# A change to a kernel

A Trainium2 kernel in raw Bass. Each change is traced through the code before it is run; then its result is given, and at the end why.

## The inputs

From the reference program:

~~~python
kernel_name = 'mk_seq_postln_d1_jaxref_r8_13f5da'
~~~

The reference program's inputs, by name, type and shape:

~~~text
L0_attn_hidden_states: float32 [2, 512, 512]
L0_attn_w_in: float32 [1284, 512]
L0_attn_conv_w: float32 [768, 4]
L0_attn_conv_b: float32 [768]
L0_attn_A_log: float32 [4]
L0_attn_D: float32 [4]
L0_attn_dt_bias: float32 [4]
L0_attn_w_out: float32 [512, 512]
L0_attn_ln1_w: float32 [512]
L0_attn_ln2_w: float32 [512]
L0_attn_gate_w: float32 [1792, 512]
L0_attn_up_w: float32 [1792, 512]
L0_attn_down_w: float32 [512, 1792]
L0_ffn_w_gate: float32 [8, 170, 64]
L0_ffn_w_up: float32 [8, 170, 64]
L0_ffn_w_down: float32 [8, 64, 170]
~~~

## The kernel

This version passes the check below. Parts that the changes do not touch are left out, as marked.

~~~python
from contextlib import ExitStack
import numpy as np
import concourse.bass as bass
from concourse import mybir
F32 = mybir.dt.float32
F32R = mybir.dt.float32r
BF16 = mybir.dt.bfloat16
ALU = mybir.AluOpType
ACT = mybir.ActivationFunctionType
P = 128
BATCH, SEQ, D = 2, 512, 512
TOK = BATCH * SEQ
TILES = TOK // P
CPB = SEQ // P
KT = D // P
HEADS = 4
CONV = 6
TAPS = 4
# ... lines 19 to 24 stand in the diff
OR = P // OCT
OM = -(-OH // OR)
OHP = OM * OR
OCT_N = OCT * OH * OD
IN_BLOCKS = 5
STREAM = IN_BLOCKS + NJ + NJ // 2
SERIES = 7
# ... lines 32 to 52 left out
def build(nc, x_rows, params, w_stream, w_out, oct_raw, out):
    sign = octonion_signs()
    with ExitStack() as ctx:
        def sem(name):
            return ctx.enter_context(nc.semaphore(name))
        def sb(name, shape, dt=F32, scope=ctx):
            return scope.enter_context(nc.sbuf_tensor(name, shape, dt))
        xr = sb("xr", [P, TILES, D])
        AH = sb("AH", [P, KT, TOK], F32R)
        AL = sb("AL", [P, KT, TOK], F32R)
        ident = sb("ident", [P, P])
# ... lines 64 to 66 left out
        veps = sb("veps", [P, 2, 1])
        bn = sb("bn", [P, 2, 6])
        mv = sb("mv", [P, 2, 2])
        rln = sb("rln", [P, 2, 1])
        oscale = sb("oscale", [P, 3])
        oth = sb("oth", [P, 2, 3])
        asum = sb("asum", [P, 3])
        gbuf = sb("gbuf", [P, 2, SEQ])
        late = ExitStack()
        wraw = sb("wraw", [P, 2, 2 * D], F32, late)
        WH = sb("WH", [P, 2, 2 * D], F32R, late)
        WL = sb("WL", [P, 2, 2 * D], F32R, late)
        mix = ExitStack()
        ZT = sb("ZT", [P, KT, TOK], F32, mix)
        XBC = sb("XBC", [P, CONV, TOK], F32, mix)
        par = sb("par", [P, C_END], F32, mix)
# ... lines 83 to 89 stand in the diff
        wdtL = sb("wdtL", [P, KT, HEADS], F32R, mix)
        U = sb("U", [P, P], F32, mix)
        ones = sb("ones", [P, P], F32, mix)
        strict = sb("strict", [P, P], F32, mix)
        onesR = sb("onesR", [P, P], F32R, mix)
        strictR = sb("strictR", [P, P], F32R, mix)
        identB = sb("identB", [P, P], BF16, mix)
        nmask = sb("nmask", [P, P], BF16, mix)
        v = sb("v", [P, TILES, HEADS], F32, mix)
        sp_e = sb("sp_e", [P, TILES, HEADS], F32, mix)
        sp_s = sb("sp_s", [P, TILES, HEADS], F32, mix)
        sp_2 = sb("sp_2", [P, TILES, HEADS], F32, mix)
        sp_p = sb("sp_p", [P, TILES, HEADS], F32, mix)
        dt = sb("dt", [P, TILES, HEADS], F32, mix)
        a = sb("a", [P, TILES, HEADS], F32, mix)
# ... lines 105 to 129 stand in the diff
        mlp.close()
        late.close()
        FH = sb("FH", [P, OM, TOK], F32R)
        FL = sb("FL", [P, OM, TOK], F32R)
        GU = sb("GU", [P, 2, KT, OCT * OHP], F32R)
        DN = sb("DN", [P, OCT, OM, OD], F32R)
        ps = [ctx.enter_context(nc.psum_tensor(f"ps{n}", [P, D], F32)) for n in range(8)]
# ... lines 137 to 140 left out
        w_in = [sem(f"w_in{n}") for n in range(2)]
        wo_in = sem("wo_in")
        oct_in = sem("oct_in")
        table_out = sem("table_out")
        gu_in, dn_in = sem("gu_in"), sem("dn_in")
        y_out = sem("y_out")
        zeroed, masks = sem("zeroed"), sem("masks")
        masks_r = sem("masks_r")
        w_hi, w_lo = sem("w_hi"), sem("w_lo")
        wo_hi, wo_lo = sem("wo_hi"), sem("wo_lo")
        sq1, r1, xn1, tr1, hi1, lo1 = (sem(n) for n in ("sq1", "r1", "xn1", "tr1", "hi1", "lo1"))
        sq2, r2, xn2, tr2, hi2, lo2 = (sem(n) for n in ("sq2", "r2", "xn2", "tr2", "hi2", "lo2"))
        wdt_hi, wdt_lo = sem("wdt_hi"), sem("wdt_lo")
# ... lines 154 to 161 stand in the diff
        gate_ps, up_ps, gate_act, unit = sem("gate_ps"), sem("up_ps"), sem("gate_act"), sem("unit")
        h_hi, h_lo, down_used = sem("h_hi"), sem("h_lo"), sem("down_used")
        acc_ps, res2, ln = sem("acc_ps"), sem("res2"), sem("ln")
        x_new, tr3, hi3, lo3 = sem("x_new"), sem("tr3"), sem("hi3"), sem("lo3")
        fgate_ps, fup_ps, fgate_act, funit, f_hi, f_lo = (
            sem(n) for n in ("fgate_ps", "fup_ps", "fgate_act", "funit", "f_hi", "f_lo"))
        eps_added = [sem("eps_added1"), sem("eps_added2")]
        var_ready, rln_ready = [sem("var3"), sem("var4")], [sem("rln3"), sem("rln4")]
        facc_ps, y_rows = sem("facc_ps"), sem("y_rows")
        cw = par[:, C_CW:C_CB].rearrange("p (c k) -> p c k", k=TAPS)
        ln_row = [par[:, C_LN1:C_LN1 + D], par[:, C_LN2:C_LN2 + D]]
        def f(ap):
            return ap.bitcast(F32)
        def tile(n):
            return slice(n * P, (n + 1) * P)
        def half(n):
            return slice(n * SEQ, (n + 1) * SEQ)
        def heads(ap):
            return ap.unsqueeze(2).broadcast_to([P, HEADS, P])
        def over_heads(ap):
            return ap.unsqueeze(1).broadcast_to([P, HEADS, P])
        IN_UNITS = IN_BLOCKS * 4
        CONV_UNITS = CONV * 2
        def in_unit(u):
            return u // 4, (u // 2) % 2, u % 2
        def n_states(c):
            return sum(1 for e in range(c) if e % CPB < CPB - 1)
        def n_carried(c):
            return sum(1 for e in range(c) if e % CPB)
        SP_ALL = 12 + SERIES
# ... lines 192 to 199 stand in the diff
            return (IN_BLOCKS + e) // 2 + 1
        def wait_w_used(eng, n):
            if n < 0:
                return
            if n < IN_BLOCKS:
                eng.wait_ge(proj, 4 * (n + 1))
            elif n < IN_BLOCKS + NJ:
                eng.wait_ge(up_ps, 2 * (n - IN_BLOCKS + 1))
            else:
                eng.wait_ge(down_used, n - IN_BLOCKS - NJ + 1)
        def hi_of(act, i, ready, done, bank):
            act.wait_ge(ready, i + 1)
            act.activation(AH[:, :, tile(i)], bank[:, :].rearrange("p (t q) -> p t q", t=KT), ACT.Copy
                           ).then_inc(done, 1)
        def lo_of(dve, i, hi, done, bank):
            dve.wait_ge(hi, i + 1)
            dve.tensor_tensor(AL[:, :, tile(i)], bank[:, :].rearrange("p (t q) -> p t q", t=KT),
                              f(AH[:, :, tile(i)]), ALU.subtract).then_inc(done, 1)
        block = ctx.enter_context(nc.Block())
        @block.sync
        def _(sync):
# ... lines 221 to 233 left out
            sync.dma_start(oraw[:, :, :], oct_raw.rearrange("m p n -> p m n")).then_inc(oct_in, 16)
            for n in range(2, IN_BLOCKS):
                load_w(n)
            for e in range(2):
                n = IN_BLOCKS + e
# ... lines 239 to 245 stand in the diff
                sync.dma_start(dn_table[s], t[:, 2, :]).then_inc(table_out, 16)
            for n in range(IN_BLOCKS, IN_BLOCKS + 2):
                sync.wait_ge(wo_lo, n - IN_BLOCKS + 1)
                sync.dma_start(wraw[:, n % 2, :], w_stream[n]
                               ).then_inc(w_in[n % 2], 16)
            sync.wait_ge(lo2, TILES)
# ... lines 252 to 270 left out
        def _(pool):
# ... lines 272 to 288 left out
            def split_w(n):
                pool.wait_ge(w_hi, n + 1)
                pool.tensor_tensor(WL[:, n % 2, :], wraw[:, n % 2, :], f(WH[:, n % 2, :]), ALU.subtract
                                   ).then_inc(w_lo, 1)
            def rstd_of(which, i, sq, r):
                pool.wait_ge(sq, i + 1)
                pool.tensor_tensor(rstd[:, which, i:i + 1], sumsq[:, which, i:i + 1], half_pow[:, 1:2], ALU.add
                                   ).then_inc(eps_added[which], 1)
                pool.wait_ge(eps_added[which], i + 1)
                pool.tensor_tensor(rstd[:, which, i:i + 1], rstd[:, which, i:i + 1], half_pow[:, 0:1], ALU.pow
                                   ).then_inc(r, 1)
            def rln_of(i, ve, re):
                pool.wait_ge(ve, i + 1)
                pool.tensor_tensor(rln[:, i % 2, :], veps[:, i % 2, :], half_pow[:, 0:1], ALU.pow).then_inc(re, 1)
            for i in range(TILES):
# ... lines 304 to 356 stand in the diff
                split_w(n)
            for i in range(TILES):
                rln_of(i, var_ready[0], rln_ready[0])
            for n in range(2 * OM):
                hf, m = divmod(n, OM)
# ... lines 362 to 367 left out
        def _(act):
            def w_hi_of(n):
                act.wait_ge(w_in[n % 2], 16 * w_loads(n))
                wait_w_used(act, n - 2)
                act.activation(WH[:, n % 2, :], wraw[:, n % 2, :], ACT.Copy).then_inc(w_hi, 1)
# ... lines 373 to 393 left out
            def conv_silu(u):
                b, hf, g = in_unit(u)
                act.wait_ge(tap, (TAPS - 1) * (u + 1))
                act.activation(XBC[:, 2 * b + g, half(hf)], pre[:, u % 2, :], ACT.Silu).then_inc(conv_act, 1)
            for u in range(CONV_UNITS):
                if u == 4:
# ... lines 400 to 451 stand in the diff
                if i:
                    act.wait_ge(sq2, i)
                else:
                    act.wait_ge(sq1, TILES)
# ... lines 456 to 481 stand in the diff
            for j in range(1, NJ):
                w_hi_of(IN_BLOCKS + j + 1)
                gate(2 * j, 2 * j)
                gate(2 * j + 1, 2 * j + 1)
# ... lines 486 to 512 left out
        def _(pe):
            def three(out_ap, sH, sL, mH, mL, start, stop):
                pe.matmul(out_ap, sH, mH, start=start, stop=False)
                pe.matmul(out_ap, sH, mL, start=False, stop=False)
                return pe.matmul(out_ap, sL, mH, start=False, stop=stop)
# ... lines 518 to 526 left out
            def in_proj(u):
                b, hf, g = in_unit(u)
                if u % 4 == 0:
                    pe.wait_ge(w_lo, b + 1)
                if b == 0:
                    pe.wait_ge(lo1, CPB * (hf + 1))
                if u >= 6:
                    if u - 6 < CONV_UNITS:
                        pe.wait_ge(tap, (TAPS - 1) * (u - 5))
                    else:
                        pe.wait_ge(z_act, u - 5 - CONV_UNITS)
                for t in range(KT):
                    w = slice((g * KT + t) * P, (g * KT + t + 1) * P)
                    mm = three(ps[u % 6][:, :], WH[:, b % 2, w], WL[:, b % 2, w],
                               AH[:, t, half(hf)], AL[:, t, half(hf)], t == 0, t == KT - 1)
                mm.then_inc(proj, 1)
# ... lines 543 to 547 left out
            turn1(5)
            in_proj(1)
            turn1(6)
            turn1(7)
# ... lines 552 to 589 stand in the diff
                pe.wait_ge(att, c + 1)
# ... lines 591 to 611 stand in the diff
                if i:
# ... lines 613 to 618 stand in the diff
                mm.then_inc(o_ps, 1)
            def turn2(i):
# ... lines 621 to 642 stand in the diff
                        mm = three(ps[2 * pair + g][:, :], WH[:, slot, w], WL[:, slot, w],
                                   AH[:, t, half(hf)], AL[:, t, half(hf)], t == 0, t == KT - 1)
                    mm.then_inc(done, 1)
            for j in range(NJ):
# ... lines 647 to 677 stand in the diff
                turn3(i)
            for n in range(2 * OM):
                hf, m = divmod(n, OM)
                if n == 0:
                    pe.wait_ge(gu_in, 16 * OCT * OCT)
                    pe.wait_ge(lo3, CPB)
# ... lines 684 to 712 left out
        def _(dve):
            def scaled_rows(i, rows, which, r, made):
                dve.wait_ge(r, i + 1)
                if which == 0 and i >= 2:
                    dve.wait_ge(tr1, i - 1)
                if which == 1 and i >= 2:
                    dve.wait_ge(tr2, i - 1)
                dve.scalar_tensor_tensor(out=xn[:, i % 2, :], in0=rows, scalar=rstd[:, which, i:i + 1],
                                         in1=ln_row[which], op0=ALU.mult, op1=ALU.mult).then_inc(made, 1)
# ... lines 722 to 734 left out
            def conv_taps(u):
                b, hf, g = in_unit(u)
                dve.wait_ge(conv0, u + 1)
                for k in range(1, TAPS):
# ... lines 739 to 741 left out
                    dve.scalar_tensor_tensor(out=o, in0=ps[u % 6][:, 0:SEQ - k],
                                             scalar=cw[:, 2 * b + g, TAPS - 1 - k:TAPS - k], in1=o,
                                             op0=ALU.mult, op1=ALU.add).then_inc(tap, 1)
            done = [0]
            def step(ins):
                done[0] += 1
                ins.then_inc(sp, 1)
# ... lines 749 to 755 stand in the diff
                                              op0=ALU.mult, op1=ALU.min))
            def softplus_rest():
                dve.wait_ge(sp_exp, 2)
                step(dve.tensor_scalar(sp_2[:, :, :], sp_e[:, :, :], 2.0, None, ALU.add))
# ... lines 760 to 771 left out
                step(dve.scalar_tensor_tensor(out=a[:, :, :], in0=dt[:, :, :], scalar=-1.0,
                                              in1=negA[:, :].unsqueeze(1).broadcast_to([P, TILES, HEADS]),
                                              op0=ALU.mult, op1=ALU.mult))
                step(dve.tensor_copy(aH[:, :, :], a[:, :, :]))
                step(dve.tensor_tensor(aL[:, :, :], a[:, :, :], f(aH[:, :, :]), ALU.subtract))
# ... lines 777 to 783 stand in the diff
            dve.wait_ge(abs_ps, 1)
            dve.tensor_scalar(oscale[:, :], ps[7][:, 0:3], 1.0 / OCT_N, None, ALU.mult).then_inc(tern, 1)
            dve.wait_ge(tern, 1)
            dve.tensor_scalar(oth[:, 0, :], oscale[:, :], 0.5, None, ALU.mult).then_inc(th, 1)
            dve.tensor_scalar(oth[:, 1, :], oscale[:, :], -0.5, None, ALU.mult).then_inc(th, 1)
            dve.wait_ge(th, 2)
            for n in range(3):
                dve.tensor_scalar(tpos[:, n, :], oraw[:, n, :], oth[:, 0, n:n + 1], None, ALU.is_gt
# ... lines 792 to 815 stand in the diff
                dve.wait_ge(s_ps, n_states(c) + 1)
                if c % CPB == 0:
                    if c:
                        dve.wait_ge(y_ps, c)
                    dve.tensor_copy(S[:, :, :].rearrange("p h q -> p (h q)"), ps[5][:, :]).then_inc(s_new, 1)
                    return
# ... lines 822 to 843 stand in the diff
                    dve.wait_ge(sq2, i - 1)
                    dve.wait_ge(xn2, i - 1)
                    dve.wait_ge(res1, i - 1)
                dve.tensor_tensor(hrow[:, i % 2, :], ps[6][:, :], xr[:, i, :], ALU.add).then_inc(h_rows, 1)
# ... lines 848 to 871 stand in the diff
            lo_of(dve, TILES - 1, hi2, lo2, ps[7])
            for n in range(1, 2 * NJ):
                mlp_unit(n, n)
            for j in range(NJ):
                dve.wait_ge(h_hi, j + 1)
                dve.tensor_tensor(AL[:, j % 4, :], hraw[:, j, :], f(AH[:, j % 4, :]), ALU.subtract
                                  ).then_inc(h_lo, 1)
            links = [0]
            def link(ins):
# ... lines 881 to 902 stand in the diff
                dve.wait_ge(fup_ps, n + 1)
                dve.scalar_tensor_tensor(out=gbuf[:, n % 2, :], in0=ps[2 * (n % 2) + 1][:, :],
                                         scalar=oscale[:, 1:2], in1=gbuf[:, n % 2, :],
                                         op0=ALU.mult, op1=ALU.mult).then_inc(funit, 1)
            for i in range(TILES):
# ... lines 908 to 914 stand in the diff
    import numpy as np
    import concourse.bacc as bacc
    from concourse.bass_utils import run_bass_kernel_spmd as run
    c = np.ascontiguousarray
    x = c(L0_attn_hidden_states).reshape(TOK, D)
    w_in, gate_w, up_w, down_w, w_out = (np.asarray(w) for w in (
# ... lines 921 to 925 left out
    order = [(D, D + P), (D + 2 * P, D + 3 * P), (D + 4 * P, D + 5 * P), (0, P), (2 * P, 3 * P)]
    blocks = [pair(group(w_in, m), group(w_in, n)) for m, n in order]
    blocks += [pair(group(gate_w, j * P), group(up_w, j * P)) for j in range(NJ)]
    down = down_w.T.reshape(NJ // 2, 2, P, D).transpose(0, 2, 1, 3).reshape(NJ // 2, P, 2 * D)
# ... lines 930 to 959 left out
~~~

## The check

Each version is built for the chip and then run in the instruction-level simulator with its race detector on. The run must end, and the outputs must be finite and agree with the reference within bounds. A version can fail by a data race, a semaphore race, a deadlock, NaN or inf, wrong values, a read of memory that it has not written, or a refusal by the build. The simulator fills memory that was never written with NaN and refuses most reads of bytes that still belong to an earlier tile.

## Change 1, to the kernel above

~~~diff
--- before.py
+++ after.py
@@ -19,6 +19,7 @@
 INTER = 1792
 NJ = INTER // P
 EPS = 1e-5
+CARRIED = TILES - BATCH
 OCT = 8
 OD = D // OCT
 OH = 170
@@ -83,7 +84,6 @@
         WOH = sb("WOH", [P, KT, D], F32R, mix)
         WOL = sb("WOL", [P, KT, D], F32R, mix)
         xn = sb("xn", [P, 2, D], F32, mix)
-        hrow = sb("hrow", [P, 2, D], F32, mix)
         pre = sb("pre", [P, 2, SEQ], F32, mix)
         junk = sb("junk", [P, D], F32, mix)
         wdtH = sb("wdtH", [P, KT, HEADS], F32R, mix)
@@ -105,25 +105,24 @@
         aH = sb("aH", [P, TILES, HEADS], F32R, mix)
         aL = sb("aL", [P, TILES, HEADS], F32R, mix)
         negA = sb("negA", [P, HEADS], F32, mix)
-        ssd = ExitStack()
-        RH = sb("RH", [P, 2, HEADS, P], F32R, ssd)
-        RL = sb("RL", [P, 2, HEADS, P], F32R, ssd)
-        LT = sb("LT", [P, HEADS, P], F32, ssd)
-        EC = sb("EC", [P, HEADS, P], F32, ssd)
-        CE = sb("CE", [P, HEADS, P], F32, ssd)
-        XW = sb("XW", [P, HEADS, P], F32, ssd)
-        AT = sb("AT", [P, HEADS, P], F32, ssd)
-        XBr = sb("XBr", [P, 2, P], F32, ssd)
-        S = sb("S", [P, HEADS, P], F32, ssd)
-        wend = sb("wend", [P, HEADS], F32, ssd)
-        yt = sb("yt", [P, HEADS, P], F32, ssd)
-        yg = sb("yg", [P, HEADS, P], F32, ssd)
-        ssd.close()
+        wend = sb("wend", [P, TILES, HEADS], F32, mix)
+        gdec = sb("gdec", [P, CARRIED, HEADS], F32, mix)
+        RH = sb("RH", [P, 2, HEADS, P], F32R, mix)
+        RL = sb("RL", [P, 2, HEADS, P], F32R, mix)
+        first = ExitStack()
+        dtT = sb("dtT", [HEADS, TOK], F32, first)
+        first.close()
+        LT = sb("LT", [P, TILES, HEADS, P], F32, mix)
+        EC = sb("EC", [P, CARRIED, HEADS, P], F32, mix)
         ter = ExitStack()
         oraw = sb("oraw", [P, 3, OHP * 4], F32, ter)
         tpos = sb("tpos", [P, 3, OHP * 4], F32, ter)
-        tneg = sb("tneg", [P, 3, OHP * 4], F32, ter)
         ter.close()
+        hrow = sb("hrow", [P, 2, D], F32, mix)
+        XW = sb("XW", [P, 2, HEADS, P], F32, mix)
+        XBr = sb("XBr", [P, 2, 2, P], F32, mix)
+        S = sb("S", [P, HEADS, P], F32, mix)
+        yg = sb("yg", [P, 2, HEADS, P], F32, mix)
         mix.close()
         mlp = ExitStack()
         hraw = sb("hraw", [P, NJ, TOK], F32, mlp)
@@ -154,8 +153,9 @@
         proj, conv0, tap, conv_act, z_act = (sem(n) for n in ("proj", "conv0", "tap", "conv_act", "z_act"))
         dt_ps, sp_exp, sp = sem("dt_ps"), sem("sp_exp"), sem("sp")
         abs_sum, abs_ps, tern, th = sem("abs_sum"), sem("abs_ps"), sem("tern"), sem("th")
-        r_made, decay_ps, xb_ps, cb_ps = sem("r_made"), sem("decay_ps"), sem("xb_ps"), sem("cb_ps")
-        decay_exp, xb_rows, att, w_end = sem("decay_exp"), sem("xb_rows"), sem("att"), sem("w_end")
+        dtT_ps, dtT_in = sem("dtT_ps"), sem("dtT_in")
+        r_made, lt_ps, ec_ps, xb_ps, cb_ps = (sem(n) for n in ("r_made", "lt_ps", "ec_ps", "xb_ps", "cb_ps"))
+        lt_exp, ec_exp, xb_rows, att, ends = (sem(n) for n in ("lt_exp", "ec_exp", "xb_rows", "att", "ends"))
         ce_made, xw_made, y_ps, s_ps, s_new = (sem(n) for n in ("ce_made", "xw_made", "y_ps", "s_ps", "s_new"))
         y_skip, y_gate, y_hi, y_lo = sem("y_skip"), sem("y_gate"), sem("y_hi"), sem("y_lo")
         o_ps, h_rows, res1 = sem("o_ps"), sem("h_rows"), sem("res1")
@@ -192,8 +192,6 @@
         def residual(pool, c):
             pool.wait_ge(h_rows, c + 1)
             pool.tensor_tensor(xr[:, c, :], xr[:, c, :], hrow[:, c % 2, :], ALU.add).then_inc(res1, 1)
-        def absj():
-            return pre[:, :, :].rearrange("p a q -> p (a q)")[:, 0:OHP * 4]
         def w_loads(n):
             return n // 2 + 1 + (1 if n >= IN_BLOCKS else 0)
         def wo_loads(e):
@@ -239,7 +237,7 @@
                 sync.wait_ge(w_lo, n - 1)
                 sync.dma_start(wraw[:, n % 2, :], w_out[e]).then_inc(w_in[n % 2], 16)
             sync.wait_ge(tern, 3)
-            for s, t in enumerate((tpos, tneg)):
+            for s, t in enumerate((tpos, oraw)):
                 for g in range(2):
                     sync.dma_start(gu_table[s, :, :, g, :], t[:, g, :].rearrange("p (j o) -> p j o", j=4)
                                    ).then_inc(table_out, 16)
@@ -304,53 +302,59 @@
                 rstd_of(0, i, sq1, r1)
                 if i == 2:
                     split_w(0)
-            for n in range(1, IN_BLOCKS):
-                split_w(n)
+            split_w(1)
+            def r_of(c):
+                if c >= 2:
+                    pool.wait_ge(lt_ps, c - 1)
+                    pool.wait_ge(ec_ps, max(1, n_carried(c - 1)))
+                pool.tensor_tensor(RH[:, c % 2], over_heads(U[:, :]), heads(f(aH[:, c, :])), ALU.mult
+                                   ).then_inc(r_made, 1)
+                pool.tensor_tensor(RL[:, c % 2], over_heads(U[:, :]), heads(f(aL[:, c, :])), ALU.mult
+                                   ).then_inc(r_made, 1)
+            def state_inputs(c):
+                if c % CPB:
+                    n = n_carried(c)
+                    pool.tensor_tensor(EC[:, n], XBC[:, 2:CONV, tile(c)], EC[:, n], ALU.mult
+                                       ).then_inc(ce_made, 1)
+                if c % CPB < CPB - 1:
+                    pool.wait_ge(xb_rows, c + 1)
+                    if c >= 2:
+                        pool.wait_ge(s_ps, n_states(c - 1))
+                    pool.tensor_tensor(XW[:, c % 2], over_heads(XBr[:, c % 2, 0, :]), heads(wend[:, c, :]),
+                                       ALU.mult).then_inc(xw_made, 1)
+            pool.wait_ge(sp, SP_ALL)
+            pool.wait_ge(masks, 5)
+            for c in range(2):
+                r_of(c)
+            split_w(2)
+            for c in range(2, CPB):
+                r_of(c)
+            split_w(3)
+            for c in range(CPB, CPB + 2):
+                r_of(c)
+            split_w(4)
+            for c in range(CPB + 2, TILES):
+                r_of(c)
             for e in range(2):
                 pool.wait_ge(wo_hi, e + 1)
                 pool.tensor_tensor(WOL[:, 2 * e:2 * e + 2, :].rearrange("p t n -> p (t n)"),
                                    wraw[:, (IN_BLOCKS + e) % 2, :],
                                    f(WOH[:, 2 * e:2 * e + 2, :].rearrange("p t n -> p (t n)")), ALU.subtract
                                    ).then_inc(wo_lo, 1)
-            def r_of(c):
-                if c >= 2:
-                    pool.wait_ge(decay_ps, c - 1)
-                pool.tensor_tensor(RH[:, c % 2], over_heads(U[:, :]), heads(f(aH[:, c, :])), ALU.mult
-                                   ).then_inc(r_made, 1)
-                pool.tensor_tensor(RL[:, c % 2], over_heads(U[:, :]), heads(f(aL[:, c, :])), ALU.mult
-                                   ).then_inc(r_made, 1)
-            def state_inputs(c):
-                pool.wait_ge(decay_exp, 2 * (c + 1))
-                if c % CPB:
-                    if c > 1:
-                        pool.wait_ge(y_ps, c)
-                    pool.tensor_tensor(CE[:, :, :], XBC[:, 2:CONV, tile(c)], EC[:, :, :], ALU.mult
-                                       ).then_inc(ce_made, 1)
-                if c % CPB < CPB - 1:
-                    pool.wait_ge(w_end, c + 1)
-                    pool.wait_ge(xb_rows, c + 1)
-                    if n_states(c):
-                        pool.wait_ge(s_ps, n_states(c))
-                    pool.tensor_tensor(XW[:, :, :], over_heads(XBr[:, 0, :]), heads(wend[:, :]), ALU.mult
-                                       ).then_inc(xw_made, 1)
-            pool.wait_ge(sp, SP_ALL)
-            pool.wait_ge(masks, 5)
+            pool.wait_ge(ends, 2)
             pool.wait_ge(table_out, 96)
-            r_of(0)
-            for c in range(TILES):
-                if c + 1 < TILES:
-                    r_of(c + 1)
-                state_inputs(c)
-                pool.wait_ge(y_hi, c + 1)
-                pool.tensor_tensor(AL[:, :, tile(c)], yg[:, :, :], f(AH[:, :, tile(c)]), ALU.subtract
+            state_inputs(0)
+            for k in range(TILES):
+                if k + 1 < TILES:
+                    state_inputs(k + 1)
+                pool.wait_ge(y_hi, k + 1)
+                pool.tensor_tensor(AL[:, :, tile(k)], yg[:, k % 2], f(AH[:, :, tile(k)]), ALU.subtract
                                    ).then_inc(y_lo, 1)
-                if c >= 1:
-                    rstd_of(1, c - 1, sq2, r2)
-                if c == 1 or c == 2:
-                    split_w(IN_BLOCKS + c - 1)
-                if c >= 2:
-                    residual(pool, c - 2)
-            residual(pool, TILES - 2)
+                if k >= 1:
+                    rstd_of(1, k - 1, sq2, r2)
+                    residual(pool, k - 1)
+                if k in (2, 3):
+                    split_w(IN_BLOCKS + k - 2)
             rstd_of(1, TILES - 1, sq2, r2)
             residual(pool, TILES - 1)
             for n in range(IN_BLOCKS + 2, STREAM):
@@ -400,52 +404,55 @@
                     w_hi_of(2)
                 if u == 8:
                     w_hi_of(3)
+                if u == 3:
+                    for hf in range(BATCH):
+                        act.wait_ge(dtT_ps, hf + 1)
+                        act.activation(dtT[:, half(hf)], ps[6 + hf][0:HEADS, :], ACT.Copy).then_inc(dtT_in, 1)
                 if u == 6:
                     act.wait_ge(sp, 2)
                     act.activation(sp_e[:, :, :], sp_s[:, :, :], ACT.Exp).then_inc(sp_exp, 1)
                     act.activation(negA[:, :], par[:, C_ALOG:C_ALOG + HEADS], ACT.Exp).then_inc(sp_exp, 1)
+                if u == 9:
+                    act.wait_ge(oct_in, 16)
+                    for n in range(3):
+                        if n:
+                            act.wait_ge(abs_sum, n)
+                        act.activation(tpos[:, 0, :], oraw[:, n, :], ACT.Abs,
+                                       accum_out=asum[:, n:n + 1]).then_inc(abs_sum, 1)
                 conv_first(u)
                 if u >= 1:
                     conv_silu(u - 1)
             conv_silu(CONV_UNITS - 1)
-            w_hi_of(4)
-            for u in range(CONV_UNITS, IN_UNITS):
+            def decays(c):
+                act.wait_ge(lt_ps, c + 1)
+                act.activation(LT[:, c].rearrange("p h q -> p (h q)"), ps[6][:, :], ACT.Exp).then_inc(lt_exp, 1)
+                if c % CPB:
+                    n = n_carried(c)
+                    act.wait_ge(ec_ps, n + 1)
+                    act.activation(EC[:, n].rearrange("p h q -> p (h q)"), ps[7][:, :], ACT.Exp
+                                   ).then_inc(ec_exp, 1)
+            def z_silu(u):
                 b, hf, g = in_unit(u)
                 act.wait_ge(proj, u + 1)
                 act.activation(ZT[:, 2 * (b - 3) + g, half(hf)], ps[u % 6][:, :], ACT.Silu).then_inc(z_act, 1)
-                if u == CONV_UNITS:
-                    act.wait_ge(oct_in, 16)
-                    act.wait_ge(conv_act, CONV_UNITS)
-                    for n in range(3):
-                        if n:
-                            act.wait_ge(abs_sum, n)
-                        act.activation(absj(), oraw[:, n, :], ACT.Abs,
-                                       accum_out=asum[:, n:n + 1]).then_inc(abs_sum, 1)
-                if u in (14, 17):
-                    e = (u - 14) // 3
-                    act.wait_ge(w_in[(IN_BLOCKS + e) % 2], 16 * wo_loads(e))
-                    act.activation(WOH[:, 2 * e:2 * e + 2, :].rearrange("p t n -> p (t n)"),
-                                   wraw[:, (IN_BLOCKS + e) % 2, :], ACT.Copy).then_inc(wo_hi, 1)
-            def decays(c):
-                act.wait_ge(decay_ps, c + 1)
-                if c >= 1:
-                    act.wait_ge(att, c)
-                    act.wait_ge(w_end, c)
-                    if n_states(c):
-                        act.wait_ge(s_new, n_states(c))
-                    if n_carried(c):
-                        act.wait_ge(ce_made, n_carried(c))
-                act.activation(LT[:, :, :].rearrange("p h q -> p (h q)"), ps[0][:, :], ACT.Exp
-                               ).then_inc(decay_exp, 1)
-                act.activation(EC[:, :, :].rearrange("p h q -> p (h q)"), ps[1][:, :], ACT.Exp
-                               ).then_inc(decay_exp, 1)
+            act.wait_ge(sp, 1)
+            for b in range(BATCH):
+                for c in range(CPB * b, CPB * (b + 1)):
+                    decays(c)
+                if b == 0:
+                    w_hi_of(4)
+                for u in range(CONV_UNITS + CPB * b, CONV_UNITS + CPB * (b + 1)):
+                    z_silu(u)
+                e = b
+                act.wait_ge(w_in[(IN_BLOCKS + e) % 2], 16 * wo_loads(e))
+                act.activation(WOH[:, 2 * e:2 * e + 2, :].rearrange("p t n -> p (t n)"),
+                               wraw[:, (IN_BLOCKS + e) % 2, :], ACT.Copy).then_inc(wo_hi, 1)
             def rows_xb(c):
                 act.wait_ge(xb_ps, c + 1)
-                if c >= 1:
-                    act.wait_ge(y_ps, c)
-                    if n_states(c):
-                        act.wait_ge(s_ps, n_states(c))
-                act.activation(XBr[:, :, :].rearrange("p a q -> p (a q)"), ps[2][:, 0:2 * P], ACT.Copy
+                if c >= 2:
+                    act.wait_ge(y_ps, c - 1)
+                    act.wait_ge(s_ps, n_states(c - 1))
+                act.activation(XBr[:, c % 2].rearrange("p a q -> p (a q)"), ps[2][:, 0:2 * P], ACT.Copy
                                ).then_inc(xb_rows, 1)
             def norm2(i):
                 act.wait_ge(h_rows, i + 1)
@@ -456,26 +463,28 @@
                 act.activation(junk[:, :], hrow[:, i % 2, :], ACT.Square, scale=float(D) ** -0.5,
                                accum_out=sumsq[:, 1, i:i + 1]).then_inc(sq2, 1)
             act.wait_ge(table_out, 96)
-            for c in range(TILES):
-                decays(c)
-                rows_xb(c)
-                if c >= 2:
-                    hi_of(act, c - 2, tr2, hi2, ps[7])
-                if c >= 1:
-                    norm2(c - 1)
-                act.wait_ge(y_gate, c + 1)
-                if c == 0:
+            rows_xb(0)
+            for k in range(TILES):
+                if k >= 3:
+                    hi_of(act, k - 3, tr2, hi2, ps[7])
+                if k + 1 < TILES:
+                    rows_xb(k + 1)
+                act.wait_ge(y_gate, k + 1)
+                if k == 0:
                     act.wait_ge(proj, IN_UNITS)
-                act.activation(AH[:, :, tile(c)], yg[:, :, :], ACT.Copy).then_inc(y_hi, 1)
-                if c in (0, 1):
-                    w_hi_of(IN_BLOCKS + c)
+                act.activation(AH[:, :, tile(k)], yg[:, k % 2], ACT.Copy).then_inc(y_hi, 1)
+                if k >= 1:
+                    norm2(k - 1)
+                if k in (1, 2):
+                    w_hi_of(IN_BLOCKS + k - 1)
+            hi_of(act, TILES - 3, tr2, hi2, ps[7])
+            norm2(TILES - 1)
             hi_of(act, TILES - 2, tr2, hi2, ps[7])
-            norm2(TILES - 1)
             def gate(n, slot):
                 act.wait_ge(gate_ps, n + 1)
                 if not isinstance(n, int) or n >= 2:
                     act.wait_ge(unit, n - 1)
-                act.activation(gbuf[:, slot % 2, :], ps[2 * (slot % 3)][:, :], ACT.Silu).then_inc(gate_act, 1)
+                act.activation(gbuf[:, slot % 2, :], ps[2 * (slot % 4)][:, :], ACT.Silu).then_inc(gate_act, 1)
             gate(0, 0)
             hi_of(act, TILES - 1, tr2, hi2, ps[7])
             gate(1, 1)
@@ -552,38 +561,50 @@
             for u in range(2, 4):
                 in_proj(u)
             pe.wait_ge(wdt_lo, 1)
-            for i in range(TILES):
+            for hf in range(BATCH):
                 for t in range(KT):
-                    mm = three(ps[7][:, HEADS * i:HEADS * (i + 1)], AH[:, t, tile(i)], AL[:, t, tile(i)],
-                               wdtH[:, t, :], wdtL[:, t, :], t == 0, t == KT - 1)
+                    mm = three(ps[6 + hf][0:HEADS, :], wdtH[:, t, :], wdtL[:, t, :],
+                               AH[:, t, half(hf)], AL[:, t, half(hf)], t == 0, t == KT - 1)
+                mm.then_inc(dtT_ps, 1)
+            in_proj(4)
+            pe.wait_ge(dtT_in, BATCH)
+            for i in range(TILES):
+                mm = pe.transpose(ps[6][:, HEADS * i:HEADS * (i + 1)], dtT[:, tile(i)],
+                                  ident[0:HEADS, 0:HEADS])
             mm.then_inc(dt_ps, 1)
-            for u in range(4, IN_UNITS):
-                in_proj(u)
-                if u == CONV_UNITS + 3:
-                    pe.wait_ge(abs_sum, 3)
-                    pe.wait_ge(sp, 1)
-                    pe.matmul(ps[7][:, 0:3], ones[:, :], asum[:, :], start=True, stop=True).then_inc(abs_ps, 1)
-            def front(c):
+            def exponents(c):
                 pe.wait_ge(r_made, 2 * (c + 1))
                 if c:
-                    pe.wait_ge(decay_exp, 2 * c)
+                    pe.wait_ge(lt_exp, c)
+                    if n_carried(c):
+                        pe.wait_ge(ec_exp, n_carried(c))
                 else:
                     pe.wait_ge(masks_r, 2)
-                    pe.wait_ge(z_act, IN_UNITS - CONV_UNITS)
+                    pe.wait_ge(tern, 1)
                 rH = RH[:, c % 2, :, :].rearrange("p h q -> p (h q)")
                 rL = RL[:, c % 2, :, :].rearrange("p h q -> p (h q)")
-                pe.matmul(ps[0][:, :], strictR[:, :], rH, start=True, stop=False)
-                pe.matmul(ps[0][:, :], strictR[:, :], rL, start=False, stop=False)
-                pe.matmul(ps[0][:, :].rearrange("p (h q) -> p h q", h=HEADS), identB[:, :],
-                          over_heads(nmask[:, :]), start=False, stop=True)
-                pe.matmul(ps[1][:, :], onesR[:, :], rH, start=True, stop=False)
-                pe.matmul(ps[1][:, :], onesR[:, :], rL, start=False, stop=True).then_inc(decay_ps, 1)
+                pe.matmul(ps[6][:, :], strictR[:, :], rH, start=True, stop=False)
+                pe.matmul(ps[6][:, :], strictR[:, :], rL, start=False, stop=False)
+                pe.matmul(ps[6][:, :].rearrange("p (h q) -> p h q", h=HEADS), identB[:, :],
+                          over_heads(nmask[:, :]), start=False, stop=True).then_inc(lt_ps, 1)
+                if c % CPB:
+                    pe.matmul(ps[7][:, :], onesR[:, :], rH, start=True, stop=False)
+                    pe.matmul(ps[7][:, :], onesR[:, :], rL, start=False, stop=True).then_inc(ec_ps, 1)
+            for u in range(5, IN_UNITS):
+                in_proj(u)
+                if u == CONV_UNITS - 1:
+                    pe.wait_ge(abs_sum, 3)
+                    pe.matmul(ps[7][:, 0:3], ones[:, :], asum[:, :], start=True, stop=True).then_inc(abs_ps, 1)
+                if u >= CONV_UNITS:
+                    exponents(u - CONV_UNITS)
+            def front(c):
                 if c:
                     pe.wait_ge(xb_rows, c)
+                    pe.wait_ge(att, c)
+                else:
+                    pe.wait_ge(z_act, 4)
                 pe.transpose(ps[2][:, 0:P], XBC[:, 0, tile(c)], ident[:, :])
                 pe.transpose(ps[2][:, P:2 * P], XBC[:, 1, tile(c)], ident[:, :]).then_inc(xb_ps, 1)
-                if c:
-                    pe.wait_ge(att, c)
                 pe.matmul(ps[3][:, :].rearrange("p (h q) -> p h q", h=HEADS), XBC[:, 1, tile(c)],
                           XBC[:, 2:CONV, tile(c)], start=True, stop=True).then_inc(cb_ps, 1)
             def back(c):
@@ -591,21 +612,24 @@
                 pe.wait_ge(xb_rows, c + 1)
                 if c:
                     pe.wait_ge(y_skip, c)
+                else:
+                    pe.wait_ge(z_act, IN_UNITS - CONV_UNITS)
                 carried = c % CPB > 0
-                mm = pe.matmul(ps[4][:, :], XBr[:, 0, :], AT[:, :, :].rearrange("p h q -> p (h q)"),
+                mm = pe.matmul(ps[4][:, :], XBr[:, c % 2, 0, :], LT[:, c].rearrange("p h q -> p (h q)"),
                                start=True, stop=not carried, skip_group_check=True)
                 if carried:
-                    pe.wait_ge(ce_made, n_carried(c) + 1)
+                    n = n_carried(c)
+                    pe.wait_ge(ce_made, n + 1)
                     pe.wait_ge(s_new, n_states(c))
                     for h in range(HEADS):
-                        mm = pe.matmul(ps[4][:, tile(h)], S[:, h, :], CE[:, h, :], start=False,
+                        mm = pe.matmul(ps[4][:, tile(h)], S[:, h, :], EC[:, n, h, :], start=False,
                                        stop=h == HEADS - 1, skip_group_check=True)
                 mm.then_inc(y_ps, 1)
                 if c % CPB < CPB - 1:
                     pe.wait_ge(xw_made, n_states(c) + 1)
                     if n_states(c):
                         pe.wait_ge(s_new, n_states(c))
-                    pe.matmul(ps[5][:, :], XBr[:, 1, :], XW[:, :, :].rearrange("p h q -> p (h q)"),
+                    pe.matmul(ps[5][:, :], XBr[:, c % 2, 1, :], XW[:, c % 2].rearrange("p h q -> p (h q)"),
                               start=True, stop=True).then_inc(s_ps, 1)
             def out_proj(i):
                 pe.wait_ge(y_lo, i + 1)
@@ -613,6 +637,7 @@
                     pe.wait_ge(h_rows, i)
                 else:
                     pe.wait_ge(wo_lo, 2)
+                    pe.wait_ge(lt_exp, TILES)
                 for t in range(KT):
                     mm = three(ps[6][:, :], AH[:, t, tile(i)], AL[:, t, tile(i)],
                                WOH[:, t, :], WOL[:, t, :], t == 0, t == KT - 1)
@@ -621,22 +646,22 @@
                 if i:
                     pe.wait_ge(lo2, i)
                 else:
-                    pe.wait_ge(tern, 1)
+                    pe.wait_ge(ec_exp, CARRIED)
                 turn(i, xn[:, i % 2, :], xn2, tr2, ps[7])
             front(0)
-            for c in range(TILES):
-                if c + 1 < TILES:
-                    front(c + 1)
-                if c >= 1:
-                    out_proj(c - 1)
-                back(c)
-                if c >= 2:
-                    turn2(c - 2)
+            for k in range(TILES):
+                if k + 1 < TILES:
+                    front(k + 1)
+                back(k)
+                if k >= 1:
+                    out_proj(k - 1)
+                if k >= 2:
+                    turn2(k - 2)
             out_proj(TILES - 1)
             turn2(TILES - 2)
             def gate_up(n, hf, slot, pair):
-                if n >= 3:
-                    pe.wait_ge(unit, n - 2)
+                if n >= 4:
+                    pe.wait_ge(unit, n - 3)
                 for g, done in enumerate((gate_ps, up_ps)):
                     for t in range(KT):
                         w = slice((g * KT + t) * P, (g * KT + t + 1) * P)
@@ -647,31 +672,31 @@
                 pe.wait_ge(w_lo, IN_BLOCKS + j + 1)
                 if j == 0:
                     pe.wait_ge(lo2, CPB)
-                gate_up(2 * j, 0, (IN_BLOCKS + j) % 2, (2 * j) % 3)
+                gate_up(2 * j, 0, (IN_BLOCKS + j) % 2, (2 * j) % 4)
                 if j == 0:
                     turn2(TILES - 1)
                     pe.wait_ge(lo2, TILES)
-                gate_up(2 * j + 1, 1, (IN_BLOCKS + j) % 2, (2 * j + 1) % 3)
+                gate_up(2 * j + 1, 1, (IN_BLOCKS + j) % 2, (2 * j + 1) % 4)
             pe.wait_ge(unit, 2 * NJ)
-            for jj in range(NJ // 2):
-                slot = (IN_BLOCKS + NJ + jj) % 2
+            def down(jj, e, i):
+                slot, j = (IN_BLOCKS + NJ + jj) % 2, 2 * jj + e
+                return three(ps[i][:, :], AH[:, j % 4, tile(i)], AL[:, j % 4, tile(i)],
+                             WH[:, slot, e * D:(e + 1) * D], WL[:, slot, e * D:(e + 1) * D],
+                             j == 0, j == NJ - 1)
+            for jj in range(NJ // 2 - 2):
                 pe.wait_ge(w_lo, IN_BLOCKS + NJ + jj + 1)
-                last = jj == NJ // 2 - 1
-                order = ([(e, i) for i in range(TILES) for e in range(2)] if last
-                         else [(e, i) for e in range(2) for i in range(TILES)])
-                if last:
-                    pe.wait_ge(h_lo, NJ)
-                for e, i in order:
-                    j = 2 * jj + e
-                    if not last and i == 0:
-                        pe.wait_ge(h_lo, j + 1)
-                    mm = three(ps[i][:, :], AH[:, j % 4, tile(i)], AL[:, j % 4, tile(i)],
-                               WH[:, slot, e * D:(e + 1) * D], WL[:, slot, e * D:(e + 1) * D],
-                               j == 0, j == NJ - 1)
-                    if last and e == 1:
-                        mm.then_inc(acc_ps, 1)
-                if not last:
-                    mm.then_inc(down_used, 1)
+                for e in range(2):
+                    pe.wait_ge(h_lo, 2 * jj + e + 1)
+                    for i in range(TILES):
+                        mm = down(jj, e, i)
+                mm.then_inc(down_used, 1)
+            pe.wait_ge(w_lo, STREAM)
+            pe.wait_ge(h_lo, NJ)
+            for i in range(TILES):
+                for jj in (NJ // 2 - 2, NJ // 2 - 1):
+                    for e in range(2):
+                        mm = down(jj, e, i)
+                mm.then_inc(acc_ps, 1)
             def turn3(i):
                 turn(i, xr[:, i, :], x_new, tr3, ps[i])
             for i in range(CPB):
@@ -749,7 +774,7 @@
                 dve.wait_ge(sp, done[0])
             def softplus_first():
                 dve.wait_ge(dt_ps, 1)
-                step(dve.tensor_tensor(v[:, :, :], ps[7][:, 0:TILES * HEADS].rearrange("p (c h) -> p c h", h=HEADS),
+                step(dve.tensor_tensor(v[:, :, :], ps[6][:, 0:TILES * HEADS].rearrange("p (c h) -> p c h", h=HEADS),
                                        par[:, C_DTB:C_DTB + HEADS].unsqueeze(1).broadcast_to([P, TILES, HEADS]),
                                        ALU.add))
                 step(dve.scalar_tensor_tensor(out=sp_s[:, :, :], in0=v[:, :, :], scalar=-1.0, in1=v[:, :, :],
@@ -777,7 +802,7 @@
                 assert done[0] == SP_ALL, done
             for u in range(CONV_UNITS):
                 conv_taps(u)
-                if u == 4:
+                if u == 3:
                     softplus_first()
                 if u == 7:
                     softplus_rest()
@@ -792,24 +817,24 @@
                                   ).then_inc(th, 1)
             dve.wait_ge(th, 5)
             for n in range(3):
-                dve.scalar_tensor_tensor(out=tneg[:, n, :], in0=oraw[:, n, :], scalar=oth[:, 1, n:n + 1],
+                dve.scalar_tensor_tensor(out=oraw[:, n, :], in0=oraw[:, n, :], scalar=oth[:, 1, n:n + 1],
                                          in1=tpos[:, n, :], op0=ALU.is_lt, op1=ALU.subtract).then_inc(th, 1)
             dve.wait_ge(th, 8)
-            dve.tensor_scalar(tpos[:, 0:2, :], tneg[:, 0:2, :], -1.0, None, ALU.mult).then_inc(tern, 1)
-            dve.tensor_scalar(tpos[:, 2, :], tneg[:, 2, :], -1.0, None, ALU.mult).then_inc(tern, 1)
+            dve.tensor_scalar(tpos[:, 0:2, :], oraw[:, 0:2, :], -1.0, None, ALU.mult).then_inc(tern, 1)
+            dve.tensor_scalar(tpos[:, 2, :], oraw[:, 2, :], -1.0, None, ALU.mult).then_inc(tern, 1)
+            dve.wait_ge(lt_exp, TILES)
+            dve.tensor_tensor(wend[:, :, :], dt[:, :, :], LT[:, :, :, P - 1], ALU.mult).then_inc(ends, 1)
+            dve.wait_ge(ec_exp, CARRIED)
+            dve.tensor_copy(gdec[:, :, :], EC[:, :, :, P - 1]).then_inc(ends, 1)
             def attention(c):
-                dve.wait_ge(decay_exp, 2 * (c + 1))
                 dve.wait_ge(cb_ps, c + 1)
-                if c:
-                    dve.wait_ge(y_ps, c)
+                if c == 0:
+                    dve.wait_ge(ends, 2)
                 for h in range(HEADS):
-                    ins = dve.scalar_tensor_tensor(out=AT[:, h, :], in0=ps[3][:, tile(h)],
-                                                   scalar=dt[:, c, h:h + 1], in1=LT[:, h, :],
+                    ins = dve.scalar_tensor_tensor(out=LT[:, c, h, :], in0=ps[3][:, tile(h)],
+                                                   scalar=dt[:, c, h:h + 1], in1=LT[:, c, h, :],
                                                    op0=ALU.mult, op1=ALU.mult)
                 ins.then_inc(att, 1)
-                if n_states(c):
-                    dve.wait_ge(xw_made, n_states(c))
-                dve.tensor_tensor(wend[:, :], dt[:, c, :], LT[:, :, P - 1], ALU.mult).then_inc(w_end, 1)
             def state(c):
                 if c % CPB == CPB - 1:
                     return
@@ -822,22 +847,21 @@
                 dve.wait_ge(y_ps, c + 1)
                 dve.wait_ge(s_new, n_states(c))
                 for h in range(HEADS):
-                    ins = dve.scalar_tensor_tensor(out=S[:, h, :], in0=S[:, h, :], scalar=EC[:, h, P - 1:P],
+                    ins = dve.scalar_tensor_tensor(out=S[:, h, :], in0=S[:, h, :],
+                                                   scalar=gdec[:, n_carried(c), h:h + 1],
                                                    in1=ps[5][:, tile(h)], op0=ALU.mult, op1=ALU.add)
                 ins.then_inc(s_new, 1)
             def y_of(c):
                 dve.wait_ge(y_ps, c + 1)
-                if c:
-                    dve.wait_ge(y_gate, c)
+                if c >= 2:
+                    dve.wait_ge(y_lo, c - 1)
                 for h in range(HEADS):
-                    ins = dve.scalar_tensor_tensor(out=yt[:, h, :], in0=XBC[:, 0, tile(c)],
+                    ins = dve.scalar_tensor_tensor(out=yg[:, c % 2, h, :], in0=XBC[:, 0, tile(c)],
                                                    scalar=par[:, C_D + h:C_D + h + 1],
                                                    in1=ps[4][:, tile(h)], op0=ALU.mult, op1=ALU.add)
                 ins.then_inc(y_skip, 1)
                 dve.wait_ge(y_skip, c + 1)
-                if c:
-                    dve.wait_ge(y_lo, c)
-                dve.tensor_tensor(yg[:, :, :], yt[:, :, :], ZT[:, :, tile(c)], ALU.mult).then_inc(y_gate, 1)
+                dve.tensor_tensor(yg[:, c % 2], yg[:, c % 2], ZT[:, :, tile(c)], ALU.mult).then_inc(y_gate, 1)
             def h_of(i):
                 dve.wait_ge(o_ps, i + 1)
                 if i >= 2:
@@ -848,24 +872,30 @@
             dve.wait_ge(table_out, 96)
             dve.wait_ge(conv_act, CONV_UNITS)
             dve.wait_ge(z_act, IN_UNITS - CONV_UNITS)
-            for c in range(TILES):
-                attention(c)
-                if c >= 1:
-                    h_of(c - 1)
-                if c >= 2:
-                    lo_of(dve, c - 2, hi2, lo2, ps[7])
-                y_of(c)
-                state(c)
-                if c >= 1:
-                    scaled_rows(c - 1, hrow[:, (c - 1) % 2, :], 1, r2, xn2)
+            def norm2(i):
+                scaled_rows(i, hrow[:, i % 2, :], 1, r2, xn2)
+            attention(0)
+            for k in range(TILES):
+                if k + 1 < TILES:
+                    attention(k + 1)
+                if k >= 3:
+                    lo_of(dve, k - 3, hi2, lo2, ps[7])
+                if k >= 2:
+                    norm2(k - 2)
+                y_of(k)
+                state(k)
+                if k >= 1:
+                    h_of(k - 1)
+            lo_of(dve, TILES - 3, hi2, lo2, ps[7])
+            norm2(TILES - 2)
             h_of(TILES - 1)
             lo_of(dve, TILES - 2, hi2, lo2, ps[7])
-            scaled_rows(TILES - 1, hrow[:, (TILES - 1) % 2, :], 1, r2, xn2)
+            norm2(TILES - 1)
             def mlp_unit(n, slot):
                 j, hf = divmod(n, 2)
                 dve.wait_ge(gate_act, n + 1)
                 dve.wait_ge(up_ps, n + 1)
-                dve.tensor_tensor(hraw[:, j, half(hf)], gbuf[:, slot % 2, :], ps[2 * (slot % 3) + 1][:, :],
+                dve.tensor_tensor(hraw[:, j, half(hf)], gbuf[:, slot % 2, :], ps[2 * (slot % 4) + 1][:, :],
                                   ALU.mult).then_inc(unit, 1)
             dve.wait_ge(res1, TILES)
             mlp_unit(0, 0)
@@ -881,22 +911,25 @@
                 links[0] += 1
                 ins.then_inc(ln, 1)
                 dve.wait_ge(ln, links[0])
-            def layernorm(i, done):
+            def moments(i, which):
                 link(dve.bn_stats(bn[:, i % 2, :], xr[:, i, :]))
                 link(dve.bn_aggr(mv[:, i % 2, :], bn[:, i % 2, :]))
-                ve, re = var_ready[done is y_rows], rln_ready[done is y_rows]
-                if i >= 2:
-                    dve.wait_ge(re, i - 1)
-                dve.tensor_scalar(veps[:, i % 2, :], mv[:, i % 2, 1:2], EPS, None, ALU.add).then_inc(ve, 1)
-                dve.wait_ge(re, i + 1)
+                dve.tensor_scalar(veps[:, i % 2, :], mv[:, i % 2, 1:2], EPS, None, ALU.add
+                                  ).then_inc(var_ready[which], 1)
+            def normalize(i, which, done):
+                dve.wait_ge(rln_ready[which], i + 1)
                 dve.tensor_scalar(xr[:, i, :], xr[:, i, :], mv[:, i % 2, 0:1], rln[:, i % 2, 0:1],
                                   ALU.subtract, ALU.mult).then_inc(done, 1)
             for i in range(TILES):
                 dve.wait_ge(acc_ps, i + 1)
                 link(dve.tensor_tensor(xr[:, i, :], xr[:, i, :], ps[i][:, :], ALU.add))
-                layernorm(i, x_new)
-                if i:
-                    lo_of(dve, i - 1, hi3, lo3, ps[i - 1])
+                moments(i, 0)
+                if i >= 1:
+                    normalize(i - 1, 0, x_new)
+                if i >= 2:
+                    lo_of(dve, i - 2, hi3, lo3, ps[i - 2])
+            normalize(TILES - 1, 0, x_new)
+            lo_of(dve, TILES - 2, hi3, lo3, ps[TILES - 2])
             lo_of(dve, TILES - 1, hi3, lo3, ps[TILES - 1])
             for n in range(2 * OM):
                 dve.wait_ge(fgate_act, n + 1)
@@ -908,7 +941,8 @@
                 dve.wait_ge(facc_ps, i + 1)
                 link(dve.scalar_tensor_tensor(out=xr[:, i, :], in0=ps[4 + i % 4][:, :], scalar=oscale[:, 2:3],
                                               in1=xr[:, i, :], op0=ALU.mult, op1=ALU.add))
-                layernorm(i, y_rows)
+                moments(i, 1)
+                normalize(i, 1, y_rows)
 def kernel(L0_attn_hidden_states, L0_attn_w_in, L0_attn_conv_w, L0_attn_conv_b, L0_attn_A_log, L0_attn_D,
            L0_attn_dt_bias, L0_attn_w_out, L0_attn_ln1_w, L0_attn_ln2_w, L0_attn_gate_w, L0_attn_up_w,
            L0_attn_down_w, L0_ffn_w_gate, L0_ffn_w_up, L0_ffn_w_down):
~~~

### Trace

1. The diff in order.
 - `CARRIED` = 8-2 = 6.
 - SBUF: `ssd` scope removed; `wend`, `gdec`, `RH`, `RL`, `LT` [P,8,4,128], `EC` [P,6,4,128] move to `mix`; `dtT` [4,TOK] in closed scope `first`, so it overlaps `LT`; `ter` (`oraw`, `tpos`) closed, overlapped by `hrow`, `XW`, `XBr`, `S`, `yg`.
 - Semaphores: `dtT_ps`, `dtT_in`, `lt_ps`, `ec_ps`, `lt_exp`, `ec_exp`, `ends`.
 - Sync stores the second table from `oraw`.
 - Pool: `r_of` moves among `split_w`; `state_inputs` writes into `EC`.
 - Act: dtT copies, Abs into `tpos[:,0]`, decays between z units, loop reordered.
 - PE: dt projection transposed, `exponents`, skewed loop, MLP with four pairs, down order.
 - DVE: softplus from ps[6], in-place ternary, `ends`, `attention` in place, `norm2`, `moments`/`normalize`.

2. Space. `LT` is 16384 B, `EC` 12288, `RH`+`RL` 8192, `hrow` 4096, `XW` 4096, `XBr` 2048, `S` 2048, `yg` 4096. Removed: `ssd` with 8192+2048×5+1024+2048+16+2048, about 23.5 KiB, though it was overlapped by `ter`. Globals and the sizes of `par` and `w_out` columns are partly left out.
 Known: `xr` 16384, `AH`,`AL` 32768, `wraw`,`WH`,`WL` 24576, `ZT` 16384, `XBC` 24576, `WOH`,`WOL` 16384, `xn` 4096, `pre` 4096, `junk` 2048, `gbuf` 4096, `ident` 512, `U` to `strictR` 2560, bf16 pair 512, small tensors about 1.3 KiB. These sum to about 147 KiB without `par`. `par` holds two rows of 512 plus some 58, about 4.2 KiB.
 New part: 8192+16384+12288+16384 = 53248 B = 52 KiB. The total is about 203 KiB plus tails, against about 208 usable. That is within 5 KiB, so in bytes: 16384+32768+512+4096+24576 = 78336; plus 16384+24576+16384+4096+4096+2048 = 67584 gives 145920; 2560+512 gives 148992; `wdtH`,`wdtL` 128; nine softplus tensors `v` to `aL` (v, sp_e, sp_s, sp_2, sp_p, dt, a, aH, aL) 9×128 = 1152; `negA` 16, `wend` 128, `gdec` 96: 150512. Plus 53248 = 203760. `par` at about 4320 gives 208080. Small globals (`veps`, `bn`, `mv`, `rln`, `oscale`, `oth`, `asum`) about 128, plus `rstd`, `sumsq`, `half_pow` about 136: 208344. The Trainium skill's SBUF page puts usable space near 208 KiB = 212992. About 4.5 KiB remain, if no unseen tensor is large. `oraw`+`tpos`: OR=16, OM=11, OHP=176, row 704, 3×704×4 = 8448 each, 16896 in total against 16384 for the five tensors placed over them. So `ter` reaches 512 B further, still inside: 208856. It fits.

3. Does `ter` overlap only the late tensors? `hrow` 4096, `XW` to 8192, `XBr` to 10240, `S` to 12288, `yg` to 16384. `oraw` covers 0..8447, `tpos` 8448..16895. The MLP tensors overlay the start of `mix`, `hraw` 14×4096 = 57344 B: `ZT`, `XBC`, `par`, and about 12 KiB of `WOH`/`WOL`, as before. The first `hraw` write follows `res1` ≥ 8. Act's and DVE's own reads of `par` in `norm2` are complete, through the waits on `xn2`, `tr2` and `hi2`, before DVE writes the `hraw` slices that cover `par`; `out_proj` reads of `WOH` precede `h_rows`, hence `res1`.

4. Who waits before writing over `ter`? Act waits `table_out` ≥ 96 before `rows_xb(0)`; Pool before `state_inputs(0)`; DVE before attention. Six DMAs: 2 tables × (2+1) = 96. DVE reads of `oraw` for tpos finish before `tern` reaches 3. Act's Abs reads precede `abs_sum`. Closed.

5. dtT over `LT`. `dtT` is 4096 B on 4 partitions, the bytes of `LT[:, 0:2]`. PE transposes read it; `dt_ps` follows; DVE `sp` ≥ 1 follows `dt_ps`; Act waits `sp` ≥ 1 before `decays`. Closed. Is `ps[6]` clear for the transposes? Act copies ps[6] and ps[7] at u == 3; PE waits `dtT_in` ≥ 2. Were ps[6], ps[7] free of `turn1(6)`, `turn1(7)`? `in_proj` for hf 1 waits `lo1` ≥ 8, set by DVE, and its Act reads precede. The first of these is u=2, before the dt matmuls. Closed. M=4 output at partitions 0:4, f32r stationary of 4 columns: legal as earlier narrow-free forms; `ps[6][0:HEADS]` is quadrant 0. The fp32 transpose has K=4, `ident[0:4,0:4]`, all at partition 0.

6. Ordering at early dt. Act u=3 waits `dtT_ps`, PE reaches it after `in_proj(0..3)` with no wait on conv. `in_proj(4)` has u<6. DVE runs `conv_taps(3)`, then `softplus_first` waits `dt_ps`, needing Act's copies at u=3, ahead of `conv_first(3)`. conv_taps(3) needs conv0 4, issued after. No cycle. Act u=6 waits `sp` ≥ 2. DVE steps at u=3 give 2. Good. `softplus_first` reads ps[6]; later `exponents(0)` writes it after `r_made`, which needs `sp` SP_ALL. Closed.

7. Abs at u==9: `tpos[:,0]` is read by nobody until DVE's is_gt, after `abs_ps` after `abs_sum` 3. Consecutive writes to it wait on `abs_sum`. PE at u=11 waits `abs_sum` ≥ 3: Act at u=9 does Abs before `conv_first(9)`; no need of PE u=11. ps[7] columns 0:3 free: Act copied ps[7] before `dtT_in` 2. PE waited it. Closed.

8. `exponents(c)` after `in_proj(12+c)`. c=0 waits `tern` ≥ 1, so ps[7] was read. DVE reaches it after all conv_taps; `in_proj(12)` waits tap for u-6=6: fine. `in_proj(12)` needs `w_lo` ≥ 4, `split_w(3)` on Pool, which sits after `r_of(0..3)`. `r_of(2)` waits `lt_ps` ≥ 1, which is signalled by `exponents(0)`, after `in_proj(12)` on PE. Block of u=12 is b=3, so `in_proj(12)` waits `w_lo` ≥ 4, i.e. split_w(0..3). Pool: `split_w(2)`, then `r_of(2)`, then `split_w(3)`. Is the loop truly ordered that way?
 PE: `in_proj(u)`: `b, hf, g = in_unit(u)`, u//4 = 3 for u=12, `if u % 4 == 0: pe.wait_ge(w_lo, b + 1)` gives ≥ 4. `exponents(u - CONV_UNITS)` with CONV_UNITS = CONV*2 = 12: so c=0 at u=12, after that `in_proj`.
 Pool: `for c in range(2, CPB): r_of(c)` with `pool.wait_ge(lt_ps, c - 1)`: c=2 needs `lt_ps` ≥ 1. `split_w(3)` comes after it on the same queue.

9. Is there another increment? `w_lo` is incremented only in Pool's `split_w`: before `r_of(2)`, calls 0, 1, 2 give w_lo = 3. `lt_ps` is incremented only in `exponents`. Thus PE holds at w_lo 3 < 4 and Pool at lt_ps 0 < 1. Recheck the block boundaries: u=8..11 is b=2 needing w_lo 3, u=12..15 is b=3, u=16..19 b=4. IN_UNITS = 20. The count stands. The printed `wait_ge(w_lo, b+1)` belongs to unchanged context, and `IN_UNITS = IN_BLOCKS * 4` confirms 20. Engine queues are in order, so neither Pool nor PE can step past its wait.

10. Remaining places, briefly. MLP four pairs use ps[0..7]; pair 3 is ps[6],ps[7], first used by n=3, after `turn2(7)` and `lo2` ≥ 8. Down jj 5 and 6 wait `h_lo` 14 with `j % 4` slots 10..13: distinct. These close.

11. Forecast: space fits narrowly by the printed sizes, and the overlaps are covered by `table_out`, `dt_ps` and `sp`. The fault is the cycle of steps 8 and 9: PE waits for the fourth weight split while Pool, ahead of that split, waits for an exponent that PE issues only after it. It holds on every schedule, and is expected to stop the run.

Verdict before the run: it deadlocks (chance of passing: 4 in 100).

### Result

The version deadlocked.

~~~text
DeadlockException: Deadlock detected!
simulate(): machine quiescent with 14 timeline(s) still parked — deadlock:
  Core 0: PL waits for PE, PE waits for PL.
  Core 0: PL is stuck at I-332 (EventSemaphore, just before kernel.py:310): lt_ps (Sem149) is 0 and must be >= 1. PE I-1401 (Matmult, kernel.py:588) would add 1, but comes 16 instructions after I-1383, where PE is stuck; 7 more instructions would add to it.
  Core 0: PE is stuck at I-1383 (EventSemaphore, just before kernel.py:524): w_lo (Sem117) is 3 and must be >= 4. PL I-340 (TensorTensor, kernel.py:2
~~~

## Trying a fix

Steps 8 and 9 found this cycle. The message's Pool line has `lt_ps` 0 against 1, the wait inside `r_of(2)`; its PE line has `w_lo` 3 against 4, the wait of `in_proj(12)`. The last line is cut. `split_w(3)` must precede `r_of(2)`.

~~~diff
--- before.py
+++ after.py
@@ -328,7 +328,7 @@
                 r_of(c)
             split_w(2)
+            split_w(3)
             for c in range(2, CPB):
                 r_of(c)
-            split_w(3)
             for c in range(CPB, CPB + 2):
                 r_of(c)
~~~

`split_w(3)` needs only the fourth `w_hi`, which Act makes at u == 8 after `proj` reaches 8, so `in_proj(12)` can start and `exponents(0)` follows. `split_w(4)` may stay: `r_of(5)` needs `lt_ps` 4 and `ec_ps` 3, both from `exponents(3)` before `in_proj(16)`. No space or count changes. The risk is a fault in the skewed main loop or in left-out lines that the early stop hid; the printed waits trace through. Chance of passing: 83 in 100.

The patched version passed the check.

The run confirms that the early `split_w(3)` removes the cycle and that no second fault was behind it; the patched version was not run on a chip. The patch cures the fault by moving one call, adds no wait, and keeps the rest of the change. It gives up some freedom on Pool: `r_of(2)` and `r_of(3)` now also queue behind the fourth `w_hi`. `split_w(4)` needs no move.

## Why change 1 failed

A wait cannot be met by an increment whose instruction is queued behind another wait that depends on it. The rule comes from the code and the message. Before the change, `for n in range(1, IN_BLOCKS): split_w(n)` ran ahead of every `r_of`, which protected the PE wait. A chip would likely hang too (not run): the Trainium skill's hang page lists unsatisfiable semaphore waits as a cause.

The trace in hindsight. Steps 8 and 9 decided it, and they hold.

One slip is in step 2: "8192+2048×5+1024+2048+16+2048, about 23.5 KiB" omits one of `yt` and `yg`. Both are 2048 B, so the removed scope was 25616 B, about 25.0 KiB. The printed terms themselves sum to 23568 B, about 23.0 KiB, not 23.5. The total the step relied on does not use that figure.

Two smaller slips do not touch the verdict. Step 3 speaks of Act's reads of `par` in `norm2`, but Act's `norm2` squares `hrow` into `junk` and reads no `par`; only DVE's `norm2` does, through `ln_row`. Step 7 treats `is_gt` as a reader of `tpos`, but it reads `oraw` and writes `tpos`; the first read of `tpos` is the `is_lt` instruction after it.

Step 2 also guessed `par` and the small tensors of left-out lines. The version reached simulation, which settles that the build found space. Step 5's "legal as earlier narrow-free forms" was asserted without a rule; the build accepted it. The failing run left the later phases untested, but the patched version ran them with the same lines and passed, which agrees with what steps 4 to 7 and 10 closed.

To carry over. When work on one queue is interleaved with work that waits on a second queue, check for each wait how far the second queue must run to signal it, and whether everything it needs from the first queue is issued before that wait.
